# A change to a kernel

A Trainium2 kernel in raw Bass. Each change is traced through the code before it is run; then its result is given, and at the end why.

## The inputs

From the reference program:

~~~python
kernel_name = 'mk_adaln_attn_ffn_d1_seqx_r8_363b51'
~~~

The reference program's inputs, by name, type and shape:

~~~text
x: float32 [128, 32, 256]
itok_B_1_198: int32 [128]
itok_B_0_6: int32 [128]
L0_cond_weights: float32 [200, 32, 32]
L0_attn_W_qkv: float32 [8192, 256]
L0_attn_W_z: float32 [4096, 256]
L0_attn_W_b: float32 [32, 256]
L0_attn_W_a: float32 [32, 256]
L0_attn_conv_w: float32 [8192, 1, 4]
L0_attn_dt_bias: float32 [32]
L0_attn_A_log: float32 [32]
L0_attn_norm_w: float32 [128]
L0_attn_W_out: float32 [256, 4096]
L0_cond2_W: float32 [256, 256]
L0_cond2_A: float32 [8, 16, 256]
L0_cond2_Bm: float32 [8, 256, 16]
L0_cond2_scalings: float32 [8]
L0_ffn_W1: float32 [1024, 256]
L0_ffn_W2: float32 [256, 1024]
L0_ffn_W3: float32 [1024, 256]
~~~

## The kernel

This version passes the check below. Parts that the changes do not touch are left out, as marked.

~~~python
from contextlib import ExitStack
import numpy as np
import concourse.bass as bass
from concourse import mybir
F32 = mybir.dt.float32
F32R = mybir.dt.float32r
I32 = mybir.dt.int32
U32 = mybir.dt.uint32
ALU = mybir.AluOpType
ACT = mybir.ActivationFunctionType
P = 128
B, T, HID = 128, 32, 256
NTOK = B * T
QB = P // T
NQUAD = NTOK // P
CH = 512
NCH = NTOK // CH
QC = CH // P
BC = CH // T
KH = HID // P
NKH, NVH, HD, TAPS = 16, 32, 128, 4
NV = NVH // NKH
NSETS = 200
RW = 2 * T + 2
NAD, RANK = 8, 16
FF = 1024
FT = FF // P
NU = NV * NCH
def build_program(nc, x, itok_set, itok_ad, cond_w, w_qk, w_vz, w_o, w_ab, gate_col, norm_w,
                  lora_w, lora_a, lora_b, scal_col, ad_col, w1, w3, w2, had, ident_in, out):
    with ExitStack() as ctx:
        def sb(name, shape, dt=F32):
            return ctx.enter_context(nc.sbuf_tensor(name, shape, dt))
        def sem(name):
            return ctx.enter_context(nc.semaphore(name))
        gathered_d = nc.dram_tensor("gathered_d", [B, T * T], F32, kind="Internal").ap()
        prods_d = nc.dram_tensor("prods_d", [NKH, B, T, RW], F32, kind="Internal").ap()
        mix_d = nc.dram_tensor("mix_d", [NKH, B, NV, T, T], F32, kind="Internal").ap()
        gates_d = nc.dram_tensor("gates_d", [2 * NVH, NTOK], F32, kind="Internal").ap()
        cums_d = nc.dram_tensor("cums_d", [B, NVH, T], F32, kind="Internal").ap()
# ... lines 41 to 50 left out
        X0 = E0 + NV * T * T
        mix = solve[:, X0:X0 + NV * T * T].rearrange("p (v s t) -> p v s t", v=NV, s=T)
        step_tmp = sb("step_tmp", [P, NV * T * T // 4])
        inv_norm = sb("inv_norm", [P, 2, T])
        gk = sb("gk", [P, 2, NV, T])
        ident = sb("ident", [P, P])
        ones = sb("ones", [P, 8])
        half = sb("half", [P, 2 * T])
        wqk_in = sb("wqk_in", [P, 4 * P + 8])
        wqk_hi = sb("wqk_hi", [P, 4, P], F32R)
        wqk_lo = sb("wqk_lo", [P, 4, P], F32R)
        taps_qk = sb("taps_qk", [P, 2, TAPS])
        wvz_in = sb("wvz_in", [P, 8 * P + 8])
        wvz_hi = sb("wvz_hi", [P, 8, P], F32R)
        wvz_lo = sb("wvz_lo", [P, 8, P], F32R)
        taps_v = sb("taps_v", [P, NV, TAPS])
        wo_in = sb("wo_in", [P, NV * HID])
        wo = sb("wo", [P, NV, HID])
        nw = sb("nw", [P, 1])
        conv = sb("conv", [P, 2, CH])
        qkT = sb("qkT", [P, 2, 2, CH])
        sqq = sb("sqq", [P, CH])
        rows = sb("rows", [P, 2, QC, RW])
        vT = sb("vT", [P, CH])
        vtok = sb("vtok", [P, CH])
        gateT = sb("gateT", [P, CH])
        yT = sb("yT", [P, 2, CH])
        ysq = sb("ysq", [P, CH])
        ms = sb("ms", [P, 2, QC])
        rstd = sb("rstd", [P, 2, QC])
        small = sb("small", [P, 8])
        idx = sb("idx", [P, 2], I32)
        def bank(name, n=1):
            return ctx.enter_context(nc.psum_tensor(name, [P, 512 * n], F32))
        psA, psB, psT, psO, psR, psS = (bank(n) for n in ("psA", "psB", "psT", "psO", "psR", "psS"))
        psW = bank("psW", 2)
        psRv = psR[:, 0:QC * RW].rearrange("p (q c) -> p q c", c=RW)
        psWv = psW[:, :].rearrange("p (q o) -> p q o", o=HID)
# ... lines 89 to 101 left out
            "q_mm", "k_mm", "q_tap", "k_tap", "q_conv", "k_conv", "q_ready", "k_ready", "qk_chain"))
        q_sq, prod_mm, rows_ev, ld_prods = map(sem, ("q_sq", "prod_mm", "rows_ev", "ld_prods"))
        ld_cums, ld_betas, diff_ready, diff_chain, dec_ready, solve_chain, mix_ready, st_mix, ld_mix = map(sem, (
            "ld_cums", "ld_betas", "diff_ready", "diff_chain", "dec_ready", "solve_chain", "mix_ready", "st_mix", "ld_mix"))
        v_mm, z_mm, v_tap, v_chain, v_conv, v_ready, v_tr, v_tok, z_ready = map(sem, (
            "v_mm", "z_mm", "v_tap", "v_chain", "v_conv", "v_ready", "v_tr", "v_tok", "z_ready"))
        o_mm, y_ready, y_sq, out_mm, ms_ready, rstd_ready, acc_done = map(sem, (
            "o_mm", "y_ready", "y_sq", "out_mm", "ms_ready", "rstd_ready", "acc_done"))
        ld_ffn, ld_ad, had_mm, had_ev, had_add, w2_ready, w_high, w_low, lora_high, lora_low, msk = map(sem, (
            "ld_ffn", "ld_ad", "had_mm", "had_ev", "had_add", "w2_ready", "w_high", "w_low", "lora_high",
            "lora_low", "msk"))
        x1_copy, x1_tr, x1_high, x1_low, xa_mm, xa_f, xa_high, xa_low, h_mm, h_high, h_low = map(sem, (
            "x1_copy", "x1_tr", "x1_high", "x1_low", "xa_mm", "xa_f", "xa_high", "xa_low", "h_mm", "h_high", "h_low"))
        up_mm, lin_mm, up_act, hid_f, hid_high, hid_low, ff_mm, ff_add, st_out = map(sem, (
            "up_mm", "lin_mm", "up_act", "hid_f", "hid_high", "hid_low", "ff_mm", "ff_add", "st_out"))
# ... lines 117 to 138 left out
        hidh = [mixbuf[:, n * 4096:(n + 1) * 4096].rearrange("p (m n) -> p m n", m=FT) for n in range(2)]
        hTh = [w[:, :, :].rearrange("p a b -> p (a b)").rearrange("p (k n) -> p k n", k=KH) for w in (wvz_hi, wvz_lo)]
        xah = [w[:, :, :].rearrange("p a b -> p (a b)") for w in (wqk_hi, wqk_lo)]
        w2a = solve[:, 0:2048].rearrange("p (j o) -> p j o", j=FT)
        w2b = solve[:, 2048:4096].rearrange("p (j o) -> p j o", j=FT)
        x1c = wvz_in[:, 0:QC * HID].rearrange("p (q h) -> p q h", q=QC)
        up_s = (vT, vtok)
        hidf = conv
        xa_m = gateT[:, :]
        maskb = sqq[:, 0:B]
        rows_flat = rows[:, :, :, :].rearrange("p b q c -> p (b q c)")
        adi = rows_flat[:, 0:B].bitcast(I32)
        adf = rows_flat[:, B:2 * B]
        outs = yT[:, :, :].rearrange("p b n -> p (b n)").rearrange("p (q o) -> p q o", o=HID)
        waits_stood = sem("waits_stood")
        TH = T // 2
        prods_kq = prods[:, :, 0:2 * T].rearrange("p s (a t) -> p s a t", a=2)
        def region(h):
            return slice(h * TH, (h + 1) * TH), slice(h * TH, T), T - h * TH
        def start_at_one(eng, *sems):
            for s in sems:
                eng.sem_inc(s, 1)
        def alone(eng):
            eng.sem_inc(waits_stood, 1)
        block = ctx.enter_context(nc.Block())
        @block.sync
        def _(sp):
# ... lines 166 to 182 left out
            sp.dma_start(wvz_in[:, :], w_vz[0]).then_inc(ld_wvz, 16)
            sp.dma_start(wo_in[:, :], w_o[0]).then_inc(ld_wo, 16)
            sp.wait_ge(wqk_ready, 1)
            sp.dma_start(wqk_in[:, :], w_qk[1]).then_inc(ld_wqk, 16)
# ... lines 187 to 195 left out
            cums_v = cums_d.rearrange("b (k v) t -> k b v t", v=NV)
            def load_decays(kk):
                sp.dma_start(gk[:, 0], cums_v[kk]).then_inc(ld_cums, 16)
            def load_betas(kk):
                sp.dma_start(gk[:, 1], beta_v[kk]).then_inc(ld_betas, 16)
            def products(w0):
                for p in range(2):
                    sp.wait_ge(st_prods[p], (w0 + NCH) * 8 + 16)
            def load_prods(kk):
                sp.dma_start(solve[:, 0:T * RW],
                             prods_d[kk].rearrange("b t w -> b (t w)")).then_inc(ld_prods, 16)
            def store_mix(kk):
                sp.wait_ge(mix_ready, kk + 1)
                sp.dma_start(mix_d[kk].rearrange("b v s t -> b (v s t)"),
                             solve[:, X0:X0 + NV * T * T]).then_inc(st_mix, 16)
            def load_mix(kk):
                sp.wait_ge(st_mix, (kk + 1) * 16)
                src = mix_d[kk].rearrange("(q b) v s t -> b v s q t", b=QB)
                for b in range(QB):
                    for v in range(NV):
                        sp.dma_start(mixT[32 * b:32 * b + 32, v, :, 32 * b:32 * b + 32],
                                     src[b, v]).then_inc(ld_mix, 16)
            def load_vz(kk):
                sp.wait_ge(wvz_ready, kk)
                sp.dma_start(wvz_in[:, :], w_vz[kk]).then_inc(ld_wvz, 16)
                sp.dma_start(wo_in[:, :], w_o[kk]).then_inc(ld_wo, 16)
            load_decays(0)
            load_betas(0)
            sp.wait_ge(diff_ready, 1)
            load_decays(1)
            products(0)
# ... lines 227 to 247 left out
            load_vz(NKH - 1)
            store_mix(NKH - 1)
            sp.wait_ge(o_mm, (NKH - 1) * NU + 1)
            load_mix(NKH - 1)
            sp.wait_ge(wqk_ready, NKH)
            sp.wait_ge(wvz_ready, NKH)
            for dst, src in ((w1_in, w1), (w3_in, w3), (w2_in, w2), (lw_in, lora_w), (la_in, lora_a),
                             (lb_in, lora_b), (hads, had), (adi, itok_ad.partition_broadcast(P)),
                             (small[:, 2:3], scal_col), (small[:, 3:4], ad_col)):
                sp.dma_start(dst, src).then_inc(ld_ffn, 16)
            outq = out.rearrange("(c q b) t h -> c (b t) q h", q=QC, b=QB)
            with sp.Fori(0, NCH) as c:
                sp.wait_ge(ff_add, c + 2)
                sp.dma_start(outq[c], outs).then_inc(st_out, 16)
            sp.wait_ge(st_out, 16 * NCH)
        @block.gpsimd
        def _(pool):
# ... lines 265 to 271 left out
            def split(hi, lo, full, ready, n_hi):
                pool.tensor_copy(hi, full).then_inc(solve_chain, 1)
                pool.wait_ge(solve_chain, n_hi)
                pool.tensor_tensor(lo, full, hi.bitcast(F32), ALU.subtract).then_inc(ready, 1)
            wab_hi = wvz_hi[:, 0:KH, :]
            wab_lo = wvz_lo[:, 0:KH, :]
            pool.wait_ge(ld_const, 16 * 4)
            split(wab_hi, wab_lo, wab_in, wab_split, 1)
            STEPS = T - 1
            SLOT_ROOM, FIRST_ROOM, POW_ROOM = 1800, 1000, 600
            def qk_rest(n):
                pool.wait_ge(wqk_high, n + 1)
                pool.tensor_tensor(wqk_lo[:, :, :], wqk_in[:, 0:4 * P].rearrange("p (a b) -> p a b", a=4),
                                   wqk_hi[:, :, :].bitcast(F32), ALU.subtract).then_inc(wqk_ready, 1)
            def vz_rest(n):
                pool.wait_ge(wvz_high, n + 1)
                pool.tensor_tensor(wvz_lo[:, :, :], wvz_in[:, 0:8 * P].rearrange("p (a b) -> p a b", a=8),
                                   wvz_hi[:, :, :].bitcast(F32), ALU.subtract).then_inc(wvz_ready, 1)
            qk_rest(0)
            pool.wait_ge(ld_gates, 16)
# ... lines 292 to 300 left out
            pool.memset(mixf, 0.0).then_inc(zero_mix, 1)
            def solve_parts(kk, base):
                done = [base]
                def link(ins):
                    ins.then_inc(solve_chain, 1)
                    done[0] += 1
                def after():
                    pool.wait_ge(solve_chain, done[0])
                def norms():
                    pool.wait_ge(ld_prods, (kk + 1) * 16)
                    alone(pool)
                    flat = solve[:, 0:T * RW]
                    diag = flat[:, 0:(T - 1) * (RW + 1) + 1:RW + 1]
                    pool.tensor_scalar(inv_norm[:, 0, :], diag, 1e-24, None, ALU.max)
                    link(pool.tensor_scalar(inv_norm[:, 1, :], prods[:, :, 2 * T], 1e-24, None, ALU.max))
                def norm_powers(n):
                    after()
                    iv = inv_norm[:, :, :].rearrange("p a t -> p (a t)")[:, n * T // 4:(n + 1) * T // 4]
                    link(pool.tensor_tensor(iv, iv, half[:, 0:T // 4], ALU.pow))
                def scale_rows(h):
                    after()
                    r, c, w = region(h)
                    p = prods_kq[:, r, :, c]
                    link(pool.tensor_tensor(p, p, inv_norm[:, 0, r].unsqueeze(2).unsqueeze(3).broadcast_to([P, TH, 2, w]),
                                            ALU.mult))
                def scale_cols(h):
                    after()
                    r, c, w = region(h)
                    p = prods_kq[:, r, :, c]
                    link(pool.tensor_tensor(p, p, inv_norm[:, :, c].unsqueeze(1).broadcast_to([P, TH, 2, w]), ALU.mult))
                def causal():
                    after()
                    alone(pool)
                    for h in range(2):
                        b = prods_kq[:, h * TH:(h + 1) * TH, 1, h * TH:(h + 1) * TH]
                        last = pool.affine_select(out=b, in_=b, compare_op=ALU.is_ge, fill=0.0, base=0,
                                                  pattern=[[-1, TH], [1, TH]], channel_multiplier=0)
                    link(last)
# ... lines 339 to 346 left out
                def decay_k(h):
                    after()
                    r, c, w = region(h)
                    link(pool.tensor_tensor(dec[:, :, r, c], dec[:, :, r, c],
                                            prods_kq[:, r, 0, c].unsqueeze(1).broadcast_to([P, NV, TH, w]), ALU.mult))
                def beta_k(h):
                    if h == 0:
                        pool.wait_ge(ld_betas, (kk + 1) * 16)
                    after()
                    r, c, w = region(h)
                    link(pool.tensor_tensor(dec[:, :, r, c], dec[:, :, r, c],
                                            gk[:, 1, :, c].unsqueeze(2).broadcast_to([P, NV, TH, w]), ALU.mult))
# ... lines 359 to 375 left out
                def if_first_store(kk_):
                    if not (isinstance(kk_, int) and kk_ == 0):
                        pool.wait_ge(st_mix, kk_ * 16)
# ... lines 379 to 402 left out
            N_PARTS = 1 + 8 + 2 + 2 + 1 + 3 * 2 + 2 * STEPS + 1
            def rstd_of(u, par):
                pool.wait_ge(ms_ready, u + 1)
                pool.tensor_tensor(rstd[:, par, :], ms[:, par, :], half[:, 0:QC], ALU.pow).then_inc(rstd_ready, 1)
# ... lines 407 to 443 left out
            def x1_chunk(c):
                pool.tensor_copy(x1c, acc[:, bass.ds(c * QC, QC), :]).then_inc(x1_copy, 1)
            def hid_rest(c):
                for m in range(FT):
                    pool.wait_ge(hid_high, c * FT + (m + 1))
                    pool.tensor_tensor(hidh[1][:, m, :], hidf[:, m % 2, :], hidh[0][:, m, :].bitcast(F32),
                                       ALU.subtract).then_inc(hid_low, 1)
# ... lines 451 to 458 left out
        def _(pe):
            start_at_one(pe, v_tr, o_mm, out_mm)
            def three(ps, hi, lo, k0, cols):
                n = 0
                for k in range(KH):
                    for w, m in ((hi, xhi), (lo, xhi), (hi, xlo)):
                        mm = pe.matmul(ps, w[:, k0 + k, :], m[:, k, cols], start=(n == 0), stop=(n == 3 * KH - 1))
                        n += 1
                return mm
# ... lines 468 to 487 left out
            def qk_proj(w, par, c, first):
                for a, bank_, conv_done, mm_done in ((0, qk_banks[par][0], q_conv, q_mm),
                                                     (1, qk_banks[par][1], k_conv, k_mm)):
                    if not first:
                        pe.wait_ge(conv_done, w - 1)
                    three(bank_[:, :], wqk_hi, wqk_lo, KH * a, bass.ds(c, CH)).then_inc(mm_done, 1)
            def prods_of(w, par):
                pe.wait_ge(q_ready, w + 1)
                pe.wait_ge(k_ready, w + 1)
                pe.wait_ge(rows_ev, w + 1)
                for q in range(QC):
                    for b in range(QB):
# ... lines 500 to 503 left out
                for q in range(QC):
                    mm = pe.matmul(psRv[:, q, 2 * T:2 * T + 1], sqq[:, q * P:(q + 1) * P], ones[:, 0:1],
                                   start=True, stop=True)
                mm.then_inc(prod_mm, 1)
            def stage1(w0, first, v_head=None):
                qk_proj(w0 + 1, 1, CH, first)
                with pe.Fori(0, NCH // 2 - 1) as c2:
                    for p in range(2):
                        w = c2 * 2 + (w0 + p)
                        qk_proj(w + 2, p, c2 * (2 * CH) + (p + 2) * CH, False)
                        prods_of(w, p)
                if v_head is not None:
                    pe.wait_ge(wvz_ready, v_head + 1)
                    pe.wait_ge(q_conv, w0 + (NCH - 1))
                    v_proj(v_head * NU, 0, 0)
                prods_of(w0 + (NCH - 2), 0)
                prods_of(w0 + (NCH - 1), 1)
            def v_proj(u, v, c):
                pe.wait_ge(v_conv, u + 1)
                three(psA[:, :], wvz_hi, wvz_lo, 4 * v, bass.ds(c, CH)).then_inc(v_mm, 1)
            def z_proj(u, v, c):
                pe.wait_ge(z_ready, u + 1)
                three(psB[:, :], wvz_hi, wvz_lo, 4 * v + 2, bass.ds(c, CH)).then_inc(z_mm, 1)
            def turn_v(u):
                pe.wait_ge(v_ready, u + 1 + 1)
                pe.wait_ge(v_tok, u + 1)
                for q in range(QC):
                    mm = pe.transpose(psT[:, q * P:(q + 1) * P], vT[:, q * P:(q + 1) * P], ident[:, :])
                mm.then_inc(v_tr, 1)
            def apply_mix(u, v, c):
                pe.wait_ge(v_tok, u + 1 + 1)
                pe.wait_ge(y_ready, u + 1)
                for q in range(QC):
                    mm = pe.matmul(psO[:, q * P:(q + 1) * P], vtok[:, q * P:(q + 1) * P],
                                   mixf[:, bass.ds(v * (NQUAD * P) + c + q * P, P)], start=True, stop=True)
                mm.then_inc(o_mm, 1)
            def out_proj(u, v, par):
                pe.wait_ge(y_sq, u + 1)
                pe.wait_ge(acc_done, u + 1)
                for q in range(QC):
                    pe.matmul(psS[:, q:q + 1], ysq[:, q * P:(q + 1) * P], ones[:, 0:1], start=True, stop=True)
                for q in range(QC):
                    mm = pe.matmul(psWv[:, q, :], yT[:, par, q * P:(q + 1) * P], wo[:, v, :], start=True, stop=True)
                mm.then_inc(out_mm, 1)
            def stage2(i, more_qk):
                u0 = i * NU
                def slot(u, c, k, head, last):
                    if head:
                        z_proj(u, k % 2, c)
                        turn_v(u)
                    if not last:
                        v_proj(u + 1, (k + 1) % 2, c + (CH if k % 2 else 0))
                    if not head:
                        turn_v(u)
                    if head:
                        pe.wait_ge(ld_mix, (i + 1) * (16 * QB * NV))
                    else:
                        z_proj(u, k % 2, c)
                    apply_mix(u, k % 2, c)
                    if not head:
                        out_proj(u - 1, (k + 1) % 2, (k + 1) % 2)
                slot(u0, 0, 0, True, False)
                slot(u0 + 1, 0, 1, False, False)
                with pe.Fori(1, NCH - 1) as c:
                    for k in range(2):
                        slot(u0 + c * 2 + k, c * CH, k, False, False)
                slot(u0 + (NU - 2), (NCH - 1) * CH, 0, False, False)
                slot(u0 + (NU - 1), (NCH - 1) * CH, 1, False, True)
                if more_qk:
                    pe.wait_ge(wqk_ready, i + 3)
                    pe.wait_ge(z_ready, u0 + (NU + 1))
                    qk_proj(i * NCH + 2 * NCH, 0, 0, False)
                out_proj(u0 + (NU - 1), 1, 1)
# ... lines 577 to 590 left out
            for j in range(FT):
                if j >= 2:
                    pe.wait_ge(had_ev, j - 1)
                pe.matmul((psA, psB)[j % 2][:, 0:HID], hads, w2_in[:, j, :], start=True, stop=True).then_inc(had_mm, 1)
            def three_of(ps, w, m, first=True, last=True):
                n, end = 0, 3 * len(w) - 1
                for a, b in zip(w, m):
                    for x_, y_ in ((0, 0), (1, 0), (0, 1)):
                        mm = pe.matmul(ps, a[x_], b[y_], start=(first and n == 0), stop=(last and n == end))
                        n += 1
                return mm
            def turn_x1(c, first):
                pe.wait_ge(x1_copy, c + 1)
                for k, ps in ((0, psT), (1, psO)):
                    if not first:
                        pe.wait_ge(xa_f, c) if k == 0 else pe.wait_ge(x1_low, c * KH)
                    for q in range(QC):
                        mm = pe.transpose(ps[:, q * P:(q + 1) * P], x1c[:, q, k * P:(k + 1) * P], ident[:, :])
                    mm.then_inc(x1_tr, 1)
            def adapters_in(c):
                pe.wait_ge(lora_low, 1)
                pe.wait_ge(x1_low, c * KH + KH)
                three_of(psT[:, :], [[h[:, k, :] for h in lah] for k in range(KH)],
                         [[h[:, k, :] for h in x1h] for k in range(KH)]).then_inc(xa_mm, 1)
            def h_out(c, first):
                pe.wait_ge(xa_low, c + 1)
                if first:
                    pe.wait_ge(had_ev, FT)
                else:
                    pe.wait_ge(hid_f, c * FT)
                for o, ps in ((0, psA), (1, psB)):
                    cols = slice(o * P, (o + 1) * P)
                    mm = three_of(ps[:, :], [[h[:, k, cols] for h in lwh] for k in range(KH)] + [[h[:, cols] for h in lbh]],
                                  [[h[:, k, :] for h in x1h] for k in range(KH)] + [xah])
                mm.then_inc(h_mm, 1)
            def up_and_lin(c):
                pe.wait_ge(w_low, 2)
# ... lines 628 to 635 left out
            def down(c, quads):
                if quads[0] == 0:
                    pe.wait_ge(w2_ready, 2)
                    pe.wait_ge(hid_low, c * FT + FT)
                    pe.wait_ge(ff_add, c + 1)
                for q in quads:
                    mm = three_of(psWv[:, q, :], [[h[:, m, q * P:(q + 1) * P] for h in hidh] for m in range(FT)],
                                  [[h[:, m, :] for h in w2h] for m in range(FT)])
                if quads[-1] == QC - 1:
                    mm.then_inc(ff_mm, 1)
            turn_x1(0, True)
            adapters_in(0)
# ... lines 648 to 654 left out
                down(c, (2, 3))
            up_and_lin(NCH - 1)
            down(NCH - 1, (0, 1))
            down(NCH - 1, (2, 3))
        @block.scalar
        def _(act):
            start_at_one(act, z_ready, v_tok, v_ready, rows_ev)
            for s in st_prods:
                act.sem_inc(s, 16)
            for g in range(NCH):
                act.wait_ge(cond_mm, g + 1)
                act.activation(xhi[:, 0, g * CH:(g + 1) * CH], psA[:, :], ACT.Copy)
                act.activation(xhi[:, 1, g * CH:(g + 1) * CH], psB[:, :], ACT.Copy).then_inc(cond_hi, 1)
            act.wait_ge(ld_cw, 16)
            for g in range(NCH):
                if g == 0:
                    act.activation(small[0:1, 6:7], small[0:1, 0:1], ACT.Copy).then_inc(gate_ev, 1)
                act.wait_ge(gate_mm, g + 1) if g else None
                ps = (psR, psS)[g % 2]
                if g == 0:
                    act.activation(small[0:1, 5:6], small[0:1, 0:1], ACT.Copy).then_inc(gate_ev, 1)
                    act.wait_ge(gate_mm, 1)
                act.activation(graw[:, g * CH:(g + 1) * CH], ps[0:2 * NVH, :], ACT.Copy).then_inc(gate_ev, 1)
            a_rows = graw[0:NVH]
            b_rows = graw[NVH:2 * NVH]
# ... lines 680 to 682 left out
            act.wait_ge(g_dve, 1)
            act.activation(gtmp[0:NVH], gtmp[0:NVH], ACT.Exp, scale=-1.0).then_inc(g_act, 1)
            act.wait_ge(g_act, 3)
            act.activation(gtmp[0:NVH], gtmp[0:NVH], ACT.Ln, bias=1.0).then_inc(g_act, 1)
            def tap_qk(w, par, first=False):
                for a, mm, tap, rd in ((0, q_mm, q_tap, q_ready), (1, k_mm, k_tap, k_ready)):
                    act.wait_ge(mm, w + 1)
                    if not first:
                        act.wait_ge(rd, w - 1)
                    act.activation(qk_conv[par][a], qk_banks[par][a][:, :], ACT.Copy,
                                   scale=taps_qk[:, a, TAPS - 1:TAPS]).then_inc(tap, 1)
            def silu_qk(w, par, first):
                if not first:
                    act.wait_ge(prod_mm, w - 1)
                for a, cv, rd in ((0, q_conv, q_ready), (1, k_conv, k_ready)):
                    act.wait_ge(cv, w + 1)
                    act.activation(qkT[:, par, 1 - a, :], qk_conv[par][a], ACT.Silu).then_inc(rd, 1)
            def square_q(w, par):
                act.wait_ge(q_ready, w + 1)
                act.activation(sqq[:, :], qkT[:, par, 1, :], ACT.Square).then_inc(q_sq, 1)
            rows_d = prods_d.rearrange("k (c q b) t w -> (k c) (b t) q w", q=QC, b=QB)
            def rows_out(w, par, first):
                act.wait_ge(prod_mm, w + 1)
                if not first:
                    act.wait_ge(st_prods[par], (w - par) * 8 + 16)
                act.activation(rows[:, par, :, 0:2 * T + 1], psRv[:, :, 0:2 * T + 1], ACT.Copy).then_inc(rows_ev, 1)
                act.wait_ge(rows_ev, w + 2)
                act.dma_start(rows_d[w], rows[:, par]).then_inc(st_prods[par], 16)
            def stage1(w0, first, v_head=None, new_vz=False):
                tap_qk(w0, 0, first)
                tap_qk(w0 + 1, 1, first)
                if new_vz:
                    act.wait_ge(out_mm, v_head * NU + 1)
                    vz_high(v_head)
                silu_qk(w0, 0, first)
                square_q(w0, 0)
                tap_qk(w0 + 2, 0)
                silu_qk(w0 + 1, 1, first)
                rows_out(w0, 0, first)
                square_q(w0 + 1, 1)
                tap_qk(w0 + 3, 1)
                with act.Fori(1, NCH // 2 - 1) as c2:
                    for p in range(2):
                        w = c2 * 2 + (w0 + p)
                        silu_qk(w, p, False)
                        rows_out(w - 1, 1 - p, False)
                        square_q(w, p)
                        tap_qk(w + 2, p)
                for p in range(2):
                    w = w0 + (NCH - 2 + p)
                    silu_qk(w, p, False)
                    rows_out(w - 1, 1 - p, False)
                    square_q(w, p)
                    if v_head is not None and p == 0:
                        tap_v(v_head * NU, 0)
                if v_head is not None:
                    silu_v(v_head * NU)
                rows_out(w0 + (NCH - 1), 1, False)
                if v_head is not None:
                    decay_exp(v_head + 1)
            def tap_v(u, v):
                act.wait_ge(v_mm, u + 1)
                act.wait_ge(v_ready, u + 1)
                act.activation(conv[:, 0, :], psA[:, :], ACT.Copy, scale=taps_v[:, v, TAPS - 1:TAPS]).then_inc(v_tap, 1)
            def silu_v(u):
                act.wait_ge(v_conv, u + 1 + 1)
                act.wait_ge(v_tr, u + 1)
                act.activation(vT[:, :], conv[:, 0, :], ACT.Silu).then_inc(v_ready, 1)
            def stage2(i, more_qk):
                u0 = i * NU
                def slot(u, k, last):
                    act.wait_ge(v_tr, u + 1 + 1)
                    act.wait_ge(o_mm, u + 1)
                    act.activation(vtok[:, :], psT[:, :], ACT.Copy).then_inc(v_tok, 1)
                    if not last:
                        tap_v(u + 1, 1 - k)
                    act.wait_ge(z_mm, u + 1)
                    act.wait_ge(y_ready, u + 1)
                    act.activation(gateT[:, :], psB[:, :], ACT.Silu).then_inc(z_ready, 1)
                    if not last:
                        silu_v(u + 1)
                    act.wait_ge(y_ready, u + 1 + 1)
                    act.wait_ge(out_mm, u + 1)
                    act.activation(ysq[:, :], yT[:, k, :], ACT.Square).then_inc(y_sq, 1)
                slot(u0, 0, False)
                slot(u0 + 1, 1, False)
                with act.Fori(1, NCH - 1) as c:
                    for k in range(2):
                        slot(u0 + c * 2 + k, k, False)
                if more_qk:
                    qk_high(i + 2)
                slot(u0 + (NU - 2), 0, False)
                slot(u0 + (NU - 1), 1, True)
            def qk_high(n):
                act.wait_ge(ld_wqk, (n + 1) * 16)
                act.activation(taps_qk[:, :, :], wqk_in[:, 4 * P:4 * P + 8].rearrange("p (a b) -> p a b", a=2), ACT.Copy)
                act.activation(wqk_hi[:, :, :], wqk_in[:, 0:4 * P].rearrange("p (a b) -> p a b", a=4),
                               ACT.Copy).then_inc(wqk_high, 1)
            def vz_high(n):
                act.wait_ge(ld_wvz, (n + 1) * 16)
                act.wait_ge(ld_wo, (n + 1) * 16)
                act.activation(taps_v[:, :, :], wvz_in[:, 8 * P:8 * P + 8].rearrange("p (a b) -> p a b", a=2), ACT.Copy)
                act.activation(wo[:, :, :], wo_in[:, :].rearrange("p (v o) -> p v o", v=NV), ACT.Copy, scale=nw[:, 0:1])
                act.activation(wvz_hi[:, :, :], wvz_in[:, 0:8 * P].rearrange("p (a b) -> p a b", a=8),
                               ACT.Copy).then_inc(wvz_high, 1)
            def decay_exp(kk):
                act.wait_ge(diff_ready, kk + 1)
                for h in range(2):
                    r, c, _ = region(h)
                    last = act.activation(dec[:, :, r, c], dec[:, :, r, c], ACT.Exp)
                last.then_inc(dec_ready, 1)
# ... lines 794 to 804 left out
            stage2(NKH - 2, False)
            act.wait_ge(out_mm, (NKH - 1) * NU + 1)
            vz_high(NKH - 1)
            tap_v((NKH - 1) * NU, 0)
            silu_v((NKH - 1) * NU)
            stage2(NKH - 1, False)
            for j in range(FT):
                act.wait_ge(had_mm, j + 1)
                if j == 0:
                    act.wait_ge(w_low, 2)
                act.activation(w2b[:, j, :], (psA, psB)[j % 2][:, 0:HID], ACT.Copy).then_inc(had_ev, 1)
            def x1_highs(c, first):
                for k, ps in ((0, psT), (1, psO)):
                    act.wait_ge(x1_tr, c * KH + (k + 1))
                    if not first:
                        act.wait_ge(h_mm, c)
                    act.activation(x1h[0][:, k, :], ps[:, :], ACT.Copy).then_inc(x1_high, 1)
            def xa_highs(c):
                act.wait_ge(xa_f, c + 1)
                act.activation(xah[0], xa_m, ACT.Copy).then_inc(xa_high, 1)
            def h_highs(c, first):
                for o, ps in ((0, psA), (1, psB)):
                    act.wait_ge(h_mm, c + 1)
                    if not first:
                        act.wait_ge(lin_mm, c * FT)
                    act.activation(hTh[0][:, o, :], ps[:, :], ACT.Copy).then_inc(h_high, 1)
            def up_highs(c, first):
                for m in range(FT + 1):
                    if m < FT:
                        act.wait_ge(up_mm, c * FT + (m + 1))
                        if not (first and m < 2):
                            act.wait_ge(hid_f, c * FT + (m - 1))
                        act.activation(up_s[m % 2][:, :], (psA, psR)[m % 2][:, :], ACT.Silu).then_inc(up_act, 1)
                    if m:
                        act.wait_ge(hid_f, c * FT + m)
                        if not first:
                            act.wait_ge(ff_mm, c)
                        act.activation(hidh[0][:, m - 1, :], hidf[:, (m - 1) % 2, :], ACT.Copy).then_inc(hid_high, 1)
            x1_highs(0, True)
            xa_highs(0)
# ... lines 845 to 851 left out
                up_highs(c, False)
                xa_highs(c + 1)
                h_highs(c + 1, False)
            up_highs(NCH - 1, False)
        @block.vector
        def _(dve):
            start_at_one(dve, v_conv, y_ready, acc_done)
            dve.wait_ge(zero_cw, 1)
            dve.wait_ge(ld_cw, 16)
            for b in range(QB):
                last = dve.tensor_copy(cw_blk[32 * b:32 * b + 32, :, 32 * b:32 * b + 32], cw[32 * b:32 * b + 32, :, :])
            last.then_inc(zero_cw, 1)
            for g in range(NCH):
# ... lines 865 to 873 left out
            dve.wait_ge(v_chain, 1)
            dve.scalar_tensor_tensor(gtmp[0:NVH], a_rows, -1.0, a_rows, ALU.mult, ALU.max).then_inc(g_dve, 1)
            dve.wait_ge(g_act, 4)
            dve.scalar_tensor_tensor(a_rows, a_rows, 0.0, gtmp[0:NVH], ALU.max, ALU.add).then_inc(g_dve, 1)
            dve.wait_ge(g_dve, 2)
            dve.tensor_scalar(a_rows, a_rows, small[0:NVH, 4:5], -1.0, ALU.mult, ALU.mult).then_inc(g_dve, 1)
            dve.wait_ge(g_dve, 3)
            dve.tensor_copy(small[0:1, 6:7], ones[0:1, 0:1]).then_inc(g_dve, 1)
            def tap(dst, ps, w, j):
                d = dst.rearrange("p (b t) -> p b t", t=T)[:, :, j:T]
                s = ps[:, :].rearrange("p (b t) -> p b t", t=T)[:, :, 0:T - j]
                return dve.scalar_tensor_tensor(d, s, w[:, TAPS - 1 - j:TAPS - j], d, ALU.mult, ALU.add)
            def conv_qk(w, par):
                banks, bufs = qk_banks[par], qk_conv[par]
                for n in range(3):
                    for a in range(2):
                        if n == 0:
                            dve.wait_ge((q_tap, k_tap)[a], w + 1)
                        else:
                            dve.wait_ge(qk_chain, w * 4 + (2 * n - 1 + a))
                        tap(bufs[a], banks[a], taps_qk[:, a, :], n + 1).then_inc(
                            qk_chain if n < 2 else (q_conv, k_conv)[a], 1)
            def conv_v(u, v):
                dve.wait_ge(v_tap, u + 1)
                for j in (1, 2, 3):
                    if j > 1:
                        dve.wait_ge(v_chain, u * 2 + j)
                    ins = tap(conv[:, 0, :], psA, taps_v[:, v, :], j)
                    ins.then_inc(v_chain if j < 3 else v_conv, 1)
            def gate_y(u, par, head):
                dve.wait_ge(o_mm, u + 1 + 1)
                dve.wait_ge(z_ready, u + 1 + 1)
                if not head:
                    dve.wait_ge(out_mm, u - 1 + 1)
                dve.tensor_tensor(yT[:, par, :], psO[:, :], gateT[:, :], ALU.mult).then_inc(y_ready, 1)
            def add_out(u, par, quad):
                dve.wait_ge(out_mm, u + 1 + 1)
                dve.tensor_scalar(ms[:, par, :], psS[:, 0:QC], 1.0 / HD, 1e-6, ALU.mult, ALU.add).then_inc(ms_ready, 1)
                dve.wait_ge(rstd_ready, u + 1)
                for q in range(QC):
                    a = acc[:, bass.ds(quad + q, 1), :].rearrange("p q o -> p (q o)")
                    last = dve.scalar_tensor_tensor(a, psWv[:, q, :], rstd[:, par, q:q + 1], a, ALU.mult, ALU.add)
                last.then_inc(acc_done, 1)
            def stage1(w0, v_head=None, last_out=False):
                conv_qk(w0, 0)
                if last_out:
                    add_out(v_head * NU - 1, 1, (NCH - 1) * QC)
                conv_qk(w0 + 1, 1)
                with dve.Fori(1, NCH // 2) as c2:
                    for p in range(2):
                        conv_qk(c2 * 2 + (w0 + p), p)
                if v_head is not None:
                    dve.wait_ge(wvz_ready, v_head + 1)
                    conv_v(v_head * NU, 0)
            def stage2(i):
                u0 = i * NU
                def slot(u, k, quad, head, last):
                    if not last:
                        conv_v(u + 1, 1 - k)
                    gate_y(u, k, head)
                    if not head:
                        add_out(u - 1, 1 - k, quad)
                slot(u0, 0, 0, True, False)
                slot(u0 + 1, 1, 0, False, False)
                with dve.Fori(1, NCH - 1) as c:
                    slot(u0 + c * 2, 0, c * QC - QC, False, False)
                    slot(u0 + c * 2 + 1, 1, c * QC, False, False)
                slot(u0 + (NU - 2), 0, (NCH - 2) * QC, False, False)
                slot(u0 + (NU - 1), 1, (NCH - 1) * QC, False, True)
# ... lines 943 to 946 left out
            dve.wait_ge(ld_x, 16)
            with dve.Fori(0, NKH - 2) as i:
                stage2(i)
                dve.wait_ge(wqk_ready, i + 3)
                stage1(i * NCH + 2 * NCH, i + 1, True)
            stage2(NKH - 2)
            add_out((NKH - 1) * NU - 1, 1, (NCH - 1) * QC)
            dve.wait_ge(wvz_ready, NKH)
            conv_v((NKH - 1) * NU, 0)
            stage2(NKH - 1)
            add_out(NKH * NU - 1, 1, (NCH - 1) * QC)
            dve.wait_ge(ld_ffn, 16 * 10)
            dve.wait_ge(z_mm, NKH * NU)
            for w, h in ((w1_in, w1h), (w3_in, w3h)):
                dve.tensor_copy(h[0], w).then_inc(w_high, 1)
            for n, (w, h) in enumerate(((w1_in, w1h), (w3_in, w3h))):
                dve.wait_ge(w_high, n + 1)
                dve.tensor_tensor(h[1], w, h[0].bitcast(F32), ALU.subtract).then_inc(w_low, 1)
            dve.tensor_copy(adf, adi).then_inc(msk, 1)
            dve.wait_ge(msk, 1)
            dve.tensor_scalar(maskb, adf, small[:, 3:4], small[:, 2:3], ALU.is_equal, ALU.mult).then_inc(msk, 1)
            dve.wait_ge(msk, 2)
            def x1_lows(c):
                for k, ps in ((0, psT), (1, psO)):
                    dve.wait_ge(x1_high, c * KH + (k + 1))
                    dve.tensor_tensor(x1h[1][:, k, :], ps[:, :], x1h[0][:, k, :].bitcast(F32),
                                      ALU.subtract).then_inc(x1_low, 1)
            def xa_lows(c, b0):
                dve.wait_ge(xa_mm, c + 1)
                dve.tensor_tensor(xa_m.rearrange("p (b t) -> p b t", t=T), psT[:, :].rearrange("p (b t) -> p b t", t=T),
                                  maskb[:, bass.ds(b0, BC)].unsqueeze(2).broadcast_to([P, BC, T]),
                                  ALU.mult).then_inc(xa_f, 1)
                dve.wait_ge(xa_high, c + 1)
                dve.tensor_tensor(xah[1], xa_m, xah[0].bitcast(F32), ALU.subtract).then_inc(xa_low, 1)
            def h_lows(c):
                for o, ps in ((0, psA), (1, psB)):
                    dve.wait_ge(h_high, c * KH + (o + 1))
                    dve.tensor_tensor(hTh[1][:, o, :], ps[:, :], hTh[0][:, o, :].bitcast(F32),
                                      ALU.subtract).then_inc(h_low, 1)
            def hidden(c, first):
                for m in range(FT):
                    dve.wait_ge(up_act, c * FT + (m + 1))
                    dve.wait_ge(lin_mm, c * FT + (m + 1))
                    if not (first and m < 2):
                        dve.wait_ge(hid_low, c * FT + (m - 1))
                    dve.tensor_tensor(hidf[:, m % 2, :], (psB, psS)[m % 2][:, :], up_s[m % 2][:, :],
                                      ALU.mult).then_inc(hid_f, 1)
            def add_x1(c, quad, first):
                dve.wait_ge(ff_mm, c + 1)
                if not first:
                    dve.wait_ge(st_out, c * 16)
                dve.tensor_tensor(outs, psWv[:, :, :], acc[:, bass.ds(quad, QC), :], ALU.add).then_inc(ff_add, 1)
            x1_lows(0)
            xa_lows(0, 0)
            src, dst = w2b, w2a
            for n, r in enumerate((1, 2, 4)):
# ... lines 1003 to 1007 left out
                dve.tensor_tensor(d[:, :, 0, :], s[:, :, 0, :], s[:, :, 1, :], ALU.add)
                dve.tensor_tensor(d[:, :, 1, :], s[:, :, 0, :], s[:, :, 1, :], ALU.subtract).then_inc(had_add, 1)
                src, dst = dst, src
                if n == 0:
                    h_lows(0)
            dve.wait_ge(had_add, 3)
            dve.tensor_scalar(dst, src, 1.0 / np.sqrt(FF), None, ALU.mult).then_inc(had_add, 1)
            dve.wait_ge(had_add, 4)
            dve.tensor_copy(w2h[0], dst).then_inc(w2_ready, 1)
            dve.wait_ge(w2_ready, 1)
            dve.tensor_tensor(w2h[1], dst, w2h[0].bitcast(F32), ALU.subtract).then_inc(w2_ready, 1)
            start_at_one(dve, ff_add)
            x1_lows(1)
# ... lines 1021 to 1032 left out
def kernel(x, itok_B_1_198, itok_B_0_6, L0_cond_weights, L0_attn_W_qkv, L0_attn_W_z, L0_attn_W_b, L0_attn_W_a,
# ... lines 1034 to 1038 left out
    def tiles(w):
        return np.asarray(w).reshape(-1, HD, KH, P).transpose(0, 3, 2, 1)
# ... lines 1041 to 1050 left out
    wo = np.asarray(L0_attn_W_out).T.reshape(NKH, NV, HD, HID).transpose(0, 2, 1, 3).reshape(NKH, HD, NV * HID)
# ... lines 1052 to 1078 left out
    for name, a in ins.items():
        a = c(a)
        arrays[f"in_{name}"] = a
        args.append(nc.dram_tensor(f"in_{name}", a.shape, mybir.dt.from_np(a.dtype), kind="ExternalInput").ap())
    args.append(nc.dram_tensor("out_0", (B, T, HID), F32, kind="ExternalOutput").ap())
# ... lines 1084 to 1087 left out
~~~

## The check

Each version is built for the chip and then run in the instruction-level simulator with its race detector on. The run must end, and the outputs must be finite and agree with the reference within bounds. A version can fail by a data race, a semaphore race, a deadlock, NaN or inf, wrong values, a read of memory that it has not written, or a refusal by the build. The simulator fills memory that was never written with NaN and refuses most reads of bytes that still belong to an earlier tile. The race detector takes semaphore waits and drains, with what follows from them, as order. Queue order serves between TensorE's matmuls and transposes, except in the row-tile case below; on another engine it does not order a compute instruction's write after an earlier compute instruction's read, whatever the distance. It also counts as data races, when nothing orders them, two engines on one PSUM bank and 32-partition quadrant, reads included; two matmuls from different row tiles of one tiling mode into one bank and quadrant; and two Pool instructions in which different Q7 cores both read or both write the same 16 partitions, the cores being counted from each operand's start partition. A wait on an engine's compute instruction covers its earlier compute instructions. Most reads of SBUF or PSUM bytes last written under another tensor's name are refused, padding included.

## Change 1, to the kernel above

~~~diff
--- before.py
+++ after.py
@@ -21,7 +21,7 @@
 NKH, NVH, HD, TAPS = 16, 32, 128, 4
 NV = NVH // NKH
 NSETS = 200
-RW = 2 * T + 2
+RW = 2 * T + 1
 NAD, RANK = 8, 16
 FF = 1024
 FT = FF // P
@@ -54,8 +54,8 @@
         inv_norm = sb("inv_norm", [P, 2, T])
         gk = sb("gk", [P, 2, NV, T])
         ident = sb("ident", [P, P])
-        ones = sb("ones", [P, 8])
-        half = sb("half", [P, 2 * T])
+        ones = sb("ones", [P, 1])
+        half = sb("half", [P, T // 4])
         wqk_in = sb("wqk_in", [P, 4 * P + 8])
         wqk_hi = sb("wqk_hi", [P, 4, P], F32R)
         wqk_lo = sb("wqk_lo", [P, 4, P], F32R)
@@ -65,17 +65,20 @@
         wvz_lo = sb("wvz_lo", [P, 8, P], F32R)
         taps_v = sb("taps_v", [P, NV, TAPS])
         wo_in = sb("wo_in", [P, NV * HID])
-        wo = sb("wo", [P, NV, HID])
+        wo_hi = sb("wo_hi", [P, NV, HID], F32R)
+        wo_lo = sb("wo_lo", [P, NV, HID], F32R)
         nw = sb("nw", [P, 1])
         conv = sb("conv", [P, 2, CH])
         qkT = sb("qkT", [P, 2, 2, CH])
+        y_halves = sb("y_halves", [P, 2, 2, CH], F32R)
+        y_hi, y_lo = ([y_halves[:, h, p, :] for p in range(2)] for h in range(2))
         sqq = sb("sqq", [P, CH])
         rows = sb("rows", [P, 2, QC, RW])
-        vT = sb("vT", [P, CH])
+        vT = qkT[:, 0, 0, :]
         vtok = sb("vtok", [P, CH])
         gateT = sb("gateT", [P, CH])
-        yT = sb("yT", [P, 2, CH])
-        ysq = sb("ysq", [P, CH])
+        yT = qkT[:, 0, 1, :]
+        ysq = sqq
         ms = sb("ms", [P, 2, QC])
         rstd = sb("rstd", [P, 2, QC])
         small = sb("small", [P, 8])
@@ -105,6 +108,7 @@
             "ld_cums", "ld_betas", "diff_ready", "diff_chain", "dec_ready", "solve_chain", "mix_ready", "st_mix", "ld_mix"))
         v_mm, z_mm, v_tap, v_chain, v_conv, v_ready, v_tr, v_tok, z_ready = map(sem, (
             "v_mm", "z_mm", "v_tap", "v_chain", "v_conv", "v_ready", "v_tr", "v_tok", "z_ready"))
+        y_high, y_low, wo_ready = map(sem, ("y_high", "y_low", "wo_ready"))
         o_mm, y_ready, y_sq, out_mm, ms_ready, rstd_ready, acc_done = map(sem, (
             "o_mm", "y_ready", "y_sq", "out_mm", "ms_ready", "rstd_ready", "acc_done"))
         ld_ffn, ld_ad, had_mm, had_ev, had_add, w2_ready, w_high, w_low, lora_high, lora_low, msk = map(sem, (
@@ -142,14 +146,14 @@
         w2a = solve[:, 0:2048].rearrange("p (j o) -> p j o", j=FT)
         w2b = solve[:, 2048:4096].rearrange("p (j o) -> p j o", j=FT)
         x1c = wvz_in[:, 0:QC * HID].rearrange("p (q h) -> p q h", q=QC)
-        up_s = (vT, vtok)
+        up_s = (vT, vtok[:, :])
         hidf = conv
         xa_m = gateT[:, :]
         maskb = sqq[:, 0:B]
         rows_flat = rows[:, :, :, :].rearrange("p b q c -> p (b q c)")
         adi = rows_flat[:, 0:B].bitcast(I32)
         adf = rows_flat[:, B:2 * B]
-        outs = yT[:, :, :].rearrange("p b n -> p (b n)").rearrange("p (q o) -> p q o", o=HID)
+        outs = qkT[:, 1, :, :].rearrange("p b n -> p (b n)").rearrange("p (q o) -> p q o", o=HID)
         waits_stood = sem("waits_stood")
         TH = T // 2
         prods_kq = prods[:, :, 0:2 * T].rearrange("p s (a t) -> p s a t", a=2)
@@ -217,6 +221,7 @@
                                      src[b, v]).then_inc(ld_mix, 16)
             def load_vz(kk):
                 sp.wait_ge(wvz_ready, kk)
+                sp.wait_ge(wo_ready, kk)
                 sp.dma_start(wvz_in[:, :], w_vz[kk]).then_inc(ld_wvz, 16)
                 sp.dma_start(wo_in[:, :], w_o[kk]).then_inc(ld_wo, 16)
             load_decays(0)
@@ -251,6 +256,7 @@
             load_mix(NKH - 1)
             sp.wait_ge(wqk_ready, NKH)
             sp.wait_ge(wvz_ready, NKH)
+            sp.wait_ge(wo_ready, NKH)
             for dst, src in ((w1_in, w1), (w3_in, w3), (w2_in, w2), (lw_in, lora_w), (la_in, lora_a),
                              (lb_in, lora_b), (hads, had), (adi, itok_ad.partition_broadcast(P)),
                              (small[:, 2:3], scal_col), (small[:, 3:4], ad_col)):
@@ -278,7 +284,7 @@
             pool.wait_ge(ld_const, 16 * 4)
             split(wab_hi, wab_lo, wab_in, wab_split, 1)
             STEPS = T - 1
-            SLOT_ROOM, FIRST_ROOM, POW_ROOM = 1800, 1000, 600
+            SLOT_ROOM, FIRST_ROOM, POW_ROOM = 2000, 1000, 600
             def qk_rest(n):
                 pool.wait_ge(wqk_high, n + 1)
                 pool.tensor_tensor(wqk_lo[:, :, :], wqk_in[:, 0:4 * P].rearrange("p (a b) -> p a b", a=4),
@@ -540,15 +546,19 @@
             def out_proj(u, v, par):
                 pe.wait_ge(y_sq, u + 1)
                 pe.wait_ge(acc_done, u + 1)
+                pe.wait_ge(y_low, u + 2)
                 for q in range(QC):
                     pe.matmul(psS[:, q:q + 1], ysq[:, q * P:(q + 1) * P], ones[:, 0:1], start=True, stop=True)
                 for q in range(QC):
-                    mm = pe.matmul(psWv[:, q, :], yT[:, par, q * P:(q + 1) * P], wo[:, v, :], start=True, stop=True)
+                    cols = slice(q * P, (q + 1) * P)
+                    for n, (y, w) in enumerate(((y_hi[par], wo_hi), (y_lo[par], wo_hi), (y_hi[par], wo_lo))):
+                        mm = pe.matmul(psWv[:, q, :], y[:, cols], w[:, v, :], start=(n == 0), stop=(n == 2))
                 mm.then_inc(out_mm, 1)
             def stage2(i, more_qk):
                 u0 = i * NU
                 def slot(u, c, k, head, last):
                     if head:
+                        pe.wait_ge(wo_ready, i + 1)
                         z_proj(u, k % 2, c)
                         turn_v(u)
                     if not last:
@@ -747,7 +757,7 @@
             def silu_v(u):
                 act.wait_ge(v_conv, u + 1 + 1)
                 act.wait_ge(v_tr, u + 1)
-                act.activation(vT[:, :], conv[:, 0, :], ACT.Silu).then_inc(v_ready, 1)
+                act.activation(vT, conv[:, 0, :], ACT.Silu).then_inc(v_ready, 1)
             def stage2(i, more_qk):
                 u0 = i * NU
                 def slot(u, k, last):
@@ -762,8 +772,9 @@
                     if not last:
                         silu_v(u + 1)
                     act.wait_ge(y_ready, u + 1 + 1)
+                    act.activation(y_hi[k], yT, ACT.Copy).then_inc(y_high, 1)
                     act.wait_ge(out_mm, u + 1)
-                    act.activation(ysq[:, :], yT[:, k, :], ACT.Square).then_inc(y_sq, 1)
+                    act.activation(ysq[:, :], yT, ACT.Square).then_inc(y_sq, 1)
                 slot(u0, 0, False)
                 slot(u0 + 1, 1, False)
                 with act.Fori(1, NCH - 1) as c:
@@ -782,7 +793,7 @@
                 act.wait_ge(ld_wvz, (n + 1) * 16)
                 act.wait_ge(ld_wo, (n + 1) * 16)
                 act.activation(taps_v[:, :, :], wvz_in[:, 8 * P:8 * P + 8].rearrange("p (a b) -> p a b", a=2), ACT.Copy)
-                act.activation(wo[:, :, :], wo_in[:, :].rearrange("p (v o) -> p v o", v=NV), ACT.Copy, scale=nw[:, 0:1])
+                act.activation(wo_hi[:, :, :], wo_in[:, :].rearrange("p (v o) -> p v o", v=NV), ACT.Copy, scale=nw[:, 0:1])
                 act.activation(wvz_hi[:, :, :], wvz_in[:, 0:8 * P].rearrange("p (a b) -> p a b", a=8),
                                ACT.Copy).then_inc(wvz_high, 1)
             def decay_exp(kk):
@@ -834,7 +845,7 @@
                         act.wait_ge(up_mm, c * FT + (m + 1))
                         if not (first and m < 2):
                             act.wait_ge(hid_f, c * FT + (m - 1))
-                        act.activation(up_s[m % 2][:, :], (psA, psR)[m % 2][:, :], ACT.Silu).then_inc(up_act, 1)
+                        act.activation(up_s[m % 2], (psA, psR)[m % 2][:, :], ACT.Silu).then_inc(up_act, 1)
                     if m:
                         act.wait_ge(hid_f, c * FT + m)
                         if not first:
@@ -855,7 +866,7 @@
             up_highs(NCH - 1, False)
         @block.vector
         def _(dve):
-            start_at_one(dve, v_conv, y_ready, acc_done)
+            start_at_one(dve, v_conv, y_ready, acc_done, y_low)
             dve.wait_ge(zero_cw, 1)
             dve.wait_ge(ld_cw, 16)
             for b in range(QB):
@@ -900,21 +911,26 @@
                         dve.wait_ge(v_chain, u * 2 + j)
                     ins = tap(conv[:, 0, :], psA, taps_v[:, v, :], j)
                     ins.then_inc(v_chain if j < 3 else v_conv, 1)
-            def gate_y(u, par, head):
+            def gate_y(u):
                 dve.wait_ge(o_mm, u + 1 + 1)
                 dve.wait_ge(z_ready, u + 1 + 1)
-                if not head:
-                    dve.wait_ge(out_mm, u - 1 + 1)
-                dve.tensor_tensor(yT[:, par, :], psO[:, :], gateT[:, :], ALU.mult).then_inc(y_ready, 1)
-            def add_out(u, par, quad):
+                dve.wait_ge(y_low, u + 1)
+                dve.tensor_tensor(yT, psO[:, :], gateT[:, :], ALU.mult).then_inc(y_ready, 1)
+            def mean_square(u, par):
                 dve.wait_ge(out_mm, u + 1 + 1)
                 dve.tensor_scalar(ms[:, par, :], psS[:, 0:QC], 1.0 / HD, 1e-6, ALU.mult, ALU.add).then_inc(ms_ready, 1)
+            def add_out(u, par, quad):
                 dve.wait_ge(rstd_ready, u + 1)
                 for q in range(QC):
                     a = acc[:, bass.ds(quad + q, 1), :].rearrange("p q o -> p (q o)")
                     last = dve.scalar_tensor_tensor(a, psWv[:, q, :], rstd[:, par, q:q + 1], a, ALU.mult, ALU.add)
                 last.then_inc(acc_done, 1)
+            def wo_rest():
+                dve.scalar_tensor_tensor(wo_lo[:, :, :], wo_in[:, :].rearrange("p (v o) -> p v o", v=NV), nw[:, 0:1],
+                                         wo_hi[:, :, :].bitcast(F32), ALU.mult, ALU.subtract).then_inc(wo_ready, 1)
             def stage1(w0, v_head=None, last_out=False):
+                if last_out:
+                    mean_square(v_head * NU - 1, 1)
                 conv_qk(w0, 0)
                 if last_out:
                     add_out(v_head * NU - 1, 1, (NCH - 1) * QC)
@@ -924,13 +940,18 @@
                         conv_qk(c2 * 2 + (w0 + p), p)
                 if v_head is not None:
                     dve.wait_ge(wvz_ready, v_head + 1)
+                    wo_rest()
                     conv_v(v_head * NU, 0)
             def stage2(i):
                 u0 = i * NU
                 def slot(u, k, quad, head, last):
                     if not last:
                         conv_v(u + 1, 1 - k)
-                    gate_y(u, k, head)
+                    gate_y(u)
+                    if not head:
+                        mean_square(u - 1, 1 - k)
+                    dve.wait_ge(y_high, u + 1)
+                    dve.tensor_tensor(y_lo[k], yT, y_hi[k].bitcast(F32), ALU.subtract).then_inc(y_low, 1)
                     if not head:
                         add_out(u - 1, 1 - k, quad)
                 slot(u0, 0, 0, True, False)
@@ -950,10 +971,13 @@
                 dve.wait_ge(wqk_ready, i + 3)
                 stage1(i * NCH + 2 * NCH, i + 1, True)
             stage2(NKH - 2)
+            mean_square((NKH - 1) * NU - 1, 1)
             add_out((NKH - 1) * NU - 1, 1, (NCH - 1) * QC)
             dve.wait_ge(wvz_ready, NKH)
+            wo_rest()
             conv_v((NKH - 1) * NU, 0)
             stage2(NKH - 1)
+            mean_square(NKH * NU - 1, 1)
             add_out(NKH * NU - 1, 1, (NCH - 1) * QC)
             dve.wait_ge(ld_ffn, 16 * 10)
             dve.wait_ge(z_mm, NKH * NU)
@@ -989,7 +1013,7 @@
                     dve.wait_ge(lin_mm, c * FT + (m + 1))
                     if not (first and m < 2):
                         dve.wait_ge(hid_low, c * FT + (m - 1))
-                    dve.tensor_tensor(hidf[:, m % 2, :], (psB, psS)[m % 2][:, :], up_s[m % 2][:, :],
+                    dve.tensor_tensor(hidf[:, m % 2, :], (psB, psS)[m % 2][:, :], up_s[m % 2],
                                       ALU.mult).then_inc(hid_f, 1)
             def add_x1(c, quad, first):
                 dve.wait_ge(ff_mm, c + 1)
~~~

### Trace

1. Hunks, in order.
 - `RW` 66 to 65: touches `prods_d`, `rows`, `psRv`, `solve[:, 0:T*RW]`, the diagonal step.
 - `ones` 8 to 1 column, `half` 64 to 8 columns.
 - `wo` becomes `wo_hi`, `wo_lo` (F32R). `y_halves` is new. `vT` = `qkT[:,0,0,:]`, `yT` = `qkT[:,0,1,:]` (single), `ysq` = `sqq`.
 - New semaphores `y_high`, `y_low`, `wo_ready`. `up_s` slicing changes; `outs` moves to `qkT[:,1]`.
 - SP: two waits on `wo_ready`. Pool: `SLOT_ROOM` 2000.
 - PE: `out_proj` waits on `y_low` and makes three F32R products per quad; the head slot waits on `wo_ready`.
 - ACT: copies `yT` to `y_hi[k]`, squares `yT`, writes `wo_hi`.
 - DVE: `y_low` starts at 1; `gate_y` waits on `y_low`; `mean_square` is split from `add_out`; `wo_rest` and the `y_lo` subtract are new.

2. Shapes. The diagonal slice ends at 31*66+1 = 2047, inside 32*65 = 2080. Column `2*T` = 64 is the last of 65. `rows[:, par, :, 0:65]` is now the full row. `rows_flat` has 520 words; `adi` and `adf` need 256. `psRv` uses 260 of 512 words. `half` is read at 0:8 and 0:4, `ones` at 0:1. `outs` has 2*512 = 1024 = 4*256 words. All fit on the printed lines.

3. Space per partition. Removed: `vT` 2048, `yT` 4096, `ysq` 2048, `wo` 2048 = 10240 bytes. Added: `wo_hi`/`wo_lo` 4096, `y_halves` 8192 = 12288. Trims: `ones` 28, `half` 224, `rows` 32, and 128 if `E0` follows `T*RW`. Growth is about 1636. Does it fit? Assumed for unprinted lines: `xhi`, `xlo`, `acc` and the mix buffer 32768 each (131072), `solve` 24704.
 - Plus `step_tmp` 2048, `inv_norm` 256, `gk` 512, `ident` 512, `ones`/`half` 36: 159140.
 - Plus the wqk group 6208, wvz group 12352, wo group 6144, `nw` 4: 183848.
 - Plus `conv` 4096, `qkT` 8192, `y_halves` 8192, `sqq` 2048, `rows` 2080, `vtok` and `gateT` 4096: 212552.
 - Plus `ms`, `rstd`, `small`, `idx` 104: 212656.

 The Trainium skill's SBUF page gives about 208 KiB usable, 212992. The estimate fits by 336 bytes, though lines 41 to 50 are not printed.

4. `yT` has one buffer now. Can `gate_y(u)` overwrite it before readers of unit u-1 end? PE no longer reads it. The DVE subtract of u-1 lifts `y_low` to u+1, and `gate_y(u)` waits for `y_low >= u+1`. That subtract waited for `y_high >= u`, covering the ACT copy. ACT's Square of u-1 precedes the gate Silu of slot u, whose `z_ready` reaches u+2; `gate_y` waits `z_ready >= u+2`. At u=0: `y_low` 1, wanted 1. At u=5: 6 and 6. At u=255: 256, set by unit 254. Every reader is covered.

5. `y_hi[k]` is written before `act.wait_ge(out_mm, u + 1)`. Does PE still read unit u-2 from it? ACT's slot u-1 ended past `out_mm >= u`, and `out_proj(u-2)` raises `out_mm` to (u-2)+2 = u. For u=2 this is `out_mm >= 2`, set by `out_proj(0)`. The DVE reader of u-2 precedes that through PE's `y_low >= u`. Closed. `y_lo[k]` in slot u follows `mean_square(u-1)`, waiting `out_mm >= u+1`; at a head's first unit the previous head's last `mean_square` came earlier.

6. PE side: `out_proj(u)` waits `y_low >= u+2`, exactly the subtract of u. `psS` is rewritten only after `acc_done >= u+1`, meaning `add_out(u-1)`, which follows `mean_square(u-1)`. For `rstd[par]`, Pool writes after `ms_ready` of u, which DVE issues after `add_out(u-2)`. In `psWv`, each quad's three-matmul group closes before the next `start`. The PSUM page says `first_mm` clears the bank's bits, not data, so the finished neighbour quad stays. Operands are F32R on both sides, written as F32R by ACT and DVE.

7. Is there a cycle? DVE slot u waits for `out_proj(u-1)`, which PE issues after `apply_mix(u)` and which needs `y_sq >= u`, `acc_done >= u`, `y_low >= u+1`: all from slot u-1 or earlier. `y_high` of u needs only `y_ready` of u and earlier ACT work, and ACT's copy stands before its `out_mm` wait. No cycle arises, at u=0, mid loop or u=255.

8. `ysq` is `sqq`. In stage 2 the Square waits `out_mm >= u+1`, so `out_proj(u-1)` has read. At u0, where a stage 1 came before, the prior reader is `prods_of`; the last `rows_out` waits on its `prod_mm`. Going back into stage 1, `square_q` stands after `act.wait_ge(out_mm, v_head * NU + 1)`, last unit included, if `new_vz` is set (the call is unprinted). `maskb` is written after the final `mean_square`, wanting `out_mm >= 257`.

9. `vT` and `yT` lie over parity 0 of `qkT`. The first `silu_v` follows `rows_out(w0+NCH-2)`, which waits for that parity-0 `prod_mm`; the par-1 products read `qkT[:,1]`. `gate_y` waits on `o_mm` and `z_ready`, later than `prods_of` and `square_q`. In the other direction, `silu_qk(w0, 0)` stands after the `out_mm` wait; `out_proj` waited for `y_sq` and `y_low`, and PE's last `turn_v` came earlier. Both directions hold.

10. `wo`. `wo_rest` waits `wvz_ready`, which Pool raises after `wvz_high`, after ACT's `wo_hi` write and its `ld_wo` wait; `nw` was ordered for ACT. The old `wo_lo` reader ended before `mean_square` at stage 1's start. Count: v_head 0, then 1 to 14, then the final one = 16 = `NKH`, given the unprinted first call with v_head 0. Can `load_vz(kk)` on SP stall what `wo_rest(kk-1)` needs? That point needs wqk set kk and wvz set kk-1, and `wvz_ready >= kk`, already demanded, lies after the `tap_qk` using set kk where `new_vz` is set; for kk = 1 SP has already issued the load of wqk set 1. Up to `wo_rest`, the rest of that stage 1 takes DMAs only from ACT. So no hang follows.

11. Final loads. Could `w1_in` or its fellows lie in `qkT`, live during the last stage 2? Their definitions are unprinted. ACT waits `w_low` 2 before writing `w2b` = `solve[:, 2048:4096]`, which suggests `solve` holds them: 6144 words against 6176. `outs` on `qkT[:,1]` is first written in the FFN, long after the last product; `vT` as `up_s[0]` is separate from it. `qk_conv` is also unprinted; no guess is made.

12. Weighing: the riskiest new access is the overwrite of the single `yT`, closed by `dve.wait_ge(y_low, u + 1)` together with the `z_ready` wait. Remaining doubt is the tight space and unprinted aliases. No fault was found in printed lines; the forecast is a pass.

Verdict before the run: it passes the check (chance of passing: 86 in 100).

### Result

The version passed the check.

## Why change 1 passed

A near version was refused by the build:

~~~text
AssertionError: ran out of SBUF while allocating tensor y_lo (dt.float32r[128, 512]); need 2048B, have 1888B (base=227456, top=229344)
  line 1101, in kernel: build_program(nc, *args)
  line 80, in build_program: y_lo = sb("y_lo", [P, CH], F32R)
  line 33, in sb: return ctx.enter_context(nc.sbuf_tensor(name, shape, dt))
~~~

From that version to this one (the hunks that bear on the fault; 14 others are left out):

~~~diff
--- before.py
+++ after.py
@@ -22,5 +22,5 @@
 NV = NVH // NKH
 NSETS = 200
-RW = 2 * T + 2
+RW = 2 * T + 1
 NAD, RANK = 8, 16
 FF = 1024
@@ -55,6 +55,6 @@
         gk = sb("gk", [P, 2, NV, T])
         ident = sb("ident", [P, P])
-        ones = sb("ones", [P, 8])
-        half = sb("half", [P, 2 * T])
+        ones = sb("ones", [P, 1])
+        half = sb("half", [P, T // 4])
         wqk_in = sb("wqk_in", [P, 4 * P + 8])
         wqk_hi = sb("wqk_hi", [P, 4, P], F32R)
@@ -71,13 +71,13 @@
         conv = sb("conv", [P, 2, CH])
         qkT = sb("qkT", [P, 2, 2, CH])
+        y_halves = sb("y_halves", [P, 2, 2, CH], F32R)
+        y_hi, y_lo = ([y_halves[:, h, p, :] for p in range(2)] for h in range(2))
         sqq = sb("sqq", [P, CH])
         rows = sb("rows", [P, 2, QC, RW])
-        vT = sb("vT", [P, CH])
+        vT = qkT[:, 0, 0, :]
         vtok = sb("vtok", [P, CH])
         gateT = sb("gateT", [P, CH])
-        yT = sb("yT", [P, CH])
-        y_hi = sb("y_hi", [P, CH], F32R)
-        y_lo = sb("y_lo", [P, CH], F32R)
-        ysq = sb("ysq", [P, CH])
+        yT = qkT[:, 0, 1, :]
+        ysq = sqq
         ms = sb("ms", [P, 2, QC])
         rstd = sb("rstd", [P, 2, QC])
@@ -915,9 +915,10 @@
                 dve.wait_ge(o_mm, u + 1 + 1)
                 dve.wait_ge(z_ready, u + 1 + 1)
-                dve.wait_ge(y_high, u + 1)
-                dve.tensor_tensor(yT[:, :], psO[:, :], gateT[:, :], ALU.mult).then_inc(y_ready, 1)
-            def add_out(u, par, quad):
+                dve.wait_ge(y_low, u + 1)
+                dve.tensor_tensor(yT, psO[:, :], gateT[:, :], ALU.mult).then_inc(y_ready, 1)
+            def mean_square(u, par):
                 dve.wait_ge(out_mm, u + 1 + 1)
                 dve.tensor_scalar(ms[:, par, :], psS[:, 0:QC], 1.0 / HD, 1e-6, ALU.mult, ALU.add).then_inc(ms_ready, 1)
+            def add_out(u, par, quad):
                 dve.wait_ge(rstd_ready, u + 1)
                 for q in range(QC):
~~~

The place likeliest to break is SBUF space. The near version stopped at `y_lo`: 2048 bytes needed, 1888 left below 229344, so 160 short. After it would still come `ysq` (2048) and `ms`, `rstd`, `small`, `idx` (104), for an end near 231656, 2312 over.

This version turns `vT` and `yT` into views of `qkT` and `ysq` into `sqq`, which saves 6144. `y_halves` takes 8192 in place of 4096 for `y_hi` and `y_lo`. That alone gives 229608, still 264 over. The trims of `ones` (28), `half` (224), `rows` (32) and likely `solve` (128, its layout is partly unprinted) bring it to about 229196, 148 under, padding aside. The deciding rule, the allocator's top, comes from the message.

The sharing must also be ordered. `dve.wait_ge(y_low, u + 1)` in `gate_y` holds the rewrite of the single `yT` until the previous subtract, which itself followed the `y_high` copy; the `z_ready` wait covers the earlier Square. `act.wait_ge(out_mm, v_head * NU + 1)` holds the next `silu_qk` off the shared `qkT` until the last `out_proj`, which waited for `y_sq` and `y_low` and stands after PE's last `turn_v`, and holds `square_q` off `sqq` until that `out_proj` has read, where the call sets `new_vz` (the call is not printed). Versions without these waits were not run.

On a chip. No chip run of this version is shown, and a pass in the simulator leaves that open.

The trace in hindsight. The forecast was right. Steps 4 to 10 closed the ordering of the shared buffers, and step 3 the space. Step 3 has one false figure: "The estimate fits by 336 bytes". The top of 229344 and the base of 227456 put the end near 229196, a margin of about 148 before padding, under step 3's own layout for `solve`. The message settles step 3's doubt about unprinted buffers closely: the near version's printed sizes plus step 3's assumptions and a 16 KiB carveout come within 156 bytes of the base. Steps 3 and 11 rested on assumed sizes or places for unprinted buffers, steps 8, 9 and 10 on unprinted calls (step 9 without saying so, since its `out_mm` wait stands only under `new_vz`); the pass supports them in the simulator.

To carry over. When a change adds SBUF buffers to a nearly full kernel and pays by making old names views of others, add up the bytes to the allocator's top, small trims included, then find for each shared buffer the wait that puts the last reader before the next writer.
